# A change to a kernel

A Trainium2 kernel in Tile for eight cores. Each change is traced through the code before it is run; then its result is given, and at the end why.

## The inputs

From the reference program:

~~~python
kernel_name = 'mk_flamingo_gated_d1_seqx_r2_9602ef'
~~~

The reference program's inputs, by name, type and shape, before any split over the cores:

~~~text
x: bfloat16 [4, 1024, 1024]
ctx_1024: bfloat16 [4, 1024, 512]
g_xattn: bfloat16 [1]
g_ffn: bfloat16 [1]
L0_xattn_Wq: bfloat16 [128, 512]
L0_xattn_bq: bfloat16 [128]
L0_xattn_Wk: bfloat16 [128, 512]
L0_xattn_bk: bfloat16 [128]
L0_ffn_W: bfloat16 [1024, 1024]
L0_ffn_b: bfloat16 [1024]
L0_ffn_lora_A: bfloat16 [8, 16, 1024]
L0_ffn_lora_B: bfloat16 [8, 1024, 16]
L0_ffn_gate_w: bfloat16 [8, 1024]
L0_ffn_gate_b: bfloat16 [8]
~~~

## The kernel

This version passes the check below.

~~~python
import concourse.bass as bass
import concourse.tile as tile
from concourse import mybir
from concourse.libnrt import (
    PhysicalAddress,
    get_dma_mask_from_physical,
    logical_to_physical_core_id,
)
from concourse.masks import make_identity
BF = mybir.dt.bfloat16
F32 = mybir.dt.float32
F32R = mybir.dt.float32r
ALU = mybir.AluOpType
ACTF = mybir.ActivationFunctionType
AX = mybir.AxisListType
POOL = mybir.EngineType.Pool
def input_shard_spec():
    bat = ("core_a", "core_b")
    all8 = ("core_a", "core_b", "hbm")
    return {
        "x": (bat, "hbm", None),
        "ctx_1024": (bat, "hbm", None),
        "L0_ffn_W": (all8, None),
        "L0_ffn_lora_A": (all8, None, None),
        "L0_ffn_lora_B": (None, all8, None),
        "L0_ffn_gate_w": (all8, None),
    }
def _bcast(ap, n):
    return ap.rearrange("(o d) -> o d", o=1).to_broadcast([128, n])
def kernel(tc, ins, outs):
    nc = tc.nc
    out = outs[0]
    x, ctx = ins["x"], ins["ctx_1024"]
    FW = 146
    PB = 8 * FW
    PAY = PB + 128
    pieces = [(lt, 512 * j, 512) for lt in range(3) for j in range(2)]
    pieces += [(3, 256 * j, 256) for j in range(4)]
    NP = len(pieces)
    with (
        tc.sbuf_pool(name="const", bufs=1) as cp,
        tc.sbuf_pool(name="work", bufs=2) as wp,
        tc.sbuf_pool(name="small", bufs=4) as sp,
        tc.psum_pool(name="pst", bufs=2) as pst,
    ):
        KT_own = cp.tile([128, 512], F32R, name="KT_own")
        KT_sib = cp.tile([128, 512], F32R, name="KT_sib")
        PT_own = [cp.tile([128, 2, 8, 128], BF, name=f"PT_own{i}") for i in range(2)]
        PT_sib = [cp.tile([128, 2, 8, 128], BF, name=f"PT_sib{i}") for i in range(2)]
        pay = cp.tile([128, PAY], BF, name="pay")
        WT = cp.tile([128, 8, PAY], BF, name="WT")
        ots = [cp.tile([128, pieces[i][2]], BF, name=f"ot{i}") for i in range(NP)]
        recv = [cp.tile([128, 7, pieces[i][2]], BF, name=f"recv{i}") for i in range(NP)]
        nc.scalar.preload_act_table_set("natural_log_exp_and_others")
        ctx_sb = cp.tile([128, 4, 512], BF, name="ctx_sb")
        ctx_v = ctx.rearrange("b (t p) c -> p (b t) c", p=128)
        wqk = cp.tile([128, 2, 512], BF, name="wqk")
        bqk = cp.tile([128, 2], BF, name="bqk")
        gts = cp.tile([128, 2], BF, name="gts")
        x_sb = cp.tile([128, 4, 2, 512], BF, name="x_sb")
        W_sb = cp.tile([128, 1024], BF, name="W_sb")
        ag = cp.tile([17, 1024], BF, name="ag")
        lb = cp.tile([128, 8, 16], BF, name="lb")
        b_sb = cp.tile([128, 1024], BF, name="b_sb")
        gb_sb = cp.tile([128, 8], BF, name="gb_sb")
        ident = cp.tile([128, 128], BF, name="ident")
        warm = cp.tile([128, 512], BF, name="warm")
        eps = cp.tile([128, 1], F32, name="eps")
        iota8 = cp.tile([128, 8], F32, name="iota8")
        bg = cp.tile([128, 1024], F32, name="bg")
        x1 = [cp.tile([128, 1024], F32, name=f"x1_{i}") for i in range(4)]
        wT = cp.tile([128, 2, 4, 128], BF, name="wT")
        cT = cp.tile([128, 2, 4, 256], BF, name="cT")
        QT = cp.tile([128, 512], F32R, name="QT")
        bqf = cp.tile([128, 2], F32, name="bqf")
        th = cp.tile([128, 2], F32, name="th")
        ng1 = cp.tile([128, 1], F32, name="ng1")
        xT = cp.tile([128, 4, 8, 128], BF, name="xT")
        pay_f = pay[:, 0:PB].rearrange("p (q f) -> p q f", q=8)
        nc.scalar.dma_start(wqk[:, 0], ins["L0_xattn_Wk"][:, :])
        for i in range(2):
            nc.sync.dma_start(ctx_sb[:, 2 * i : 2 * i + 2], ctx_v[:, 2 * i : 2 * i + 2])
        nc.scalar.dma_start(wqk[:, 1], ins["L0_xattn_Wq"][:, :])
        make_identity(nc, ident[:])
        with nc.allow_non_contiguous_dma("bias columns"):
            nc.gpsimd.dma_start(bqk[:, 0:1], ins["L0_xattn_bk"].rearrange("(d o) -> d o", o=1))
            nc.gpsimd.dma_start(bqk[:, 1:2], ins["L0_xattn_bq"].rearrange("(d o) -> d o", o=1))
        nc.gpsimd.dma_start(gts[:, 0:1], _bcast(ins["g_xattn"], 1))
        nc.gpsimd.dma_start(gts[:, 1:2], _bcast(ins["g_ffn"], 1))
        nc.sync.dma_start(W_sb[:], ins["L0_ffn_W"][:, :])
        pid_sp = nc.sync.partition_id()
        h_sp = pid_sp % 2
        x_v = x.rearrange("b (t p) c -> p (b t) c", p=128)
        def load_x(eng, h, u):
            for j in range(2):
                off = h * 512 if j == 0 else 512 - h * 512
                eng.dma_start(x_sb[:, 2 * u : 2 * u + 2, j, :], x_v[:, 2 * u : 2 * u + 2, bass.ds(off, 512)])
        load_x(nc.sync, h_sp, 0)
        nc.sync.dma_start(lb[:], ins["L0_ffn_lora_B"].rearrange("e o r -> o e r"))
        nc.sync.dma_start(ag[0:16], ins["L0_ffn_lora_A"].rearrange("e r d -> (e r) d"))
        nc.sync.dma_start(ag[16:17], ins["L0_ffn_gate_w"][:, :])
        nc.vector.memset(warm[:], 0.0)
        nc.vector.memset(eps[:], 1e-5)
        nc.vector.memset(pay_f[:, :, 145:146], 0.0)
        order = {mybir.EngineType.PE, mybir.EngineType.Activation, mybir.EngineType.DVE, POOL, mybir.EngineType.SP}
        with (
            tc.collective(
                replica_groups=[list(range(8))],
                shared_outs=[KT_sib[:], WT[:]] + [t[:] for t in PT_sib] + [t[:] for t in recv],
                sems=5 + NP,
            ) as cc,
            tc.manual_schedule(engines=order),
        ):
            s_w, s_k, s_p0, s_p1, s_l = cc.sems[:5]
            s_out = cc.sems[5:]
            def route(arm, t):
                me = arm.logical % 8
                ph = logical_to_physical_core_id(
                    arm.logical - me + t, arm.node_id_4, trn_type="TRN2"
                )
                pa = PhysicalAddress.from_phys(ph, node_id=arm.node_id_4)
                return pa, get_dma_mask_from_physical(arm.pa.phys, ph)
            def send_sib(dst, src, sem):
                counts = set()
                for arm in tc.SwitchCoreId([POOL]):
                    pa, mask = route(arm, (arm.logical % 8) ^ 1)
                    cc.remote_dma(
                        dst, src, remote_sem=sem, pid=pa.pnc, routing_id=pa.rid, dma_engine_mask=mask
                    )
                    counts.add(mask.bit_count())
                (n,) = counts
                return n
            def send_out(i, src):
                for arm in tc.SwitchCoreId([POOL]):
                    me = arm.logical % 8
                    if me == 0:
                        total = 0
                        for r in range(1, 8):
                            ph = logical_to_physical_core_id(
                                arm.logical + r, arm.node_id_4, trn_type="TRN2"
                            )
                            total += get_dma_mask_from_physical(ph, arm.pa.phys).bit_count()
                        cc.wait_inc(s_out[i], total, acquire=[recv[i][:]])
                    else:
                        pa, mask = route(arm, 0)
                        cc.remote_dma(
                            recv[i][:, me - 1],
                            src,
                            remote_sem=s_out[i],
                            pid=pa.pnc,
                            routing_id=pa.rid,
                            dma_engine_mask=mask,
                            local_sem=s_l,
                        )
                        if i == NP - 1:
                            cc.wait_inc(
                                s_l,
                                NP * mask.bit_count(),
                                acquire_for_writing=[t[:] for t in ots],
                                block_collective=True,
                            )
            h_dve = nc.vector.partition_id() % 2
            h_act = nc.scalar.partition_id() % 2
            def w_t(j, eng):
                pw = pst.tile([128, 4, 128], BF, name="tp")
                for c in range(4):
                    nc.tensor.transpose(pw[:, c], wqk[:, j, c * 128 : (c + 1) * 128], ident[:])
                if eng == 0:
                    nc.vector.tensor_copy(wT[:, j], pw[:])
                else:
                    nc.scalar.copy(wT[:, j], pw[:])
            def c_t(g):
                for h in range(2):
                    pc = pss.tile([128, 2, 2, 128], BF, name="ct")
                    for t in range(2):
                        for c in range(2):
                            cc_ = (2 * h + c) * 128
                            nc.tensor.transpose(pc[:, c, t], ctx_sb[:, 2 * g + t, cc_ : cc_ + 128], ident[:])
                    nc.vector.tensor_copy(cT[:, g, 2 * h : 2 * h + 2], pc[:].rearrange("p c t n -> p c (t n)"))
            def proj(pk, j, src, dst, g, eng):
                for c in range(4):
                    nc.tensor.matmul(pk[:], wT[:, j, c], src(c), start=(c == 0), stop=(c == 3))
                d = dst[:, g * 256 : (g + 1) * 256]
                if eng == 0:
                    nc.vector.tensor_scalar(
                        out=d, in0=pk[:], scalar1=bqf[:, j : j + 1], scalar2=None, op0=ALU.add
                    )
                else:
                    nc.scalar.activation(d, pk[:], ACTF.Identity, bias=bqf[:, j : j + 1], scale=1.0)
            def proj_k(g):
                pk = psm.tile([128, 256], F32, name="mm")
                proj(pk, 0, lambda c: cT[:, g, c], KT_own, g, 1 - g)
            def proj_q(g):
                pk = pst.tile([128, 256], F32, name="tp")
                proj(pk, 1, lambda c: cT[:, g, c], QT, g, g)
            with (
                tc.psum_pool(name="psk", bufs=2, reuse_waits="tile") as psm,
                tc.psum_pool(name="pss", bufs=4, reuse_waits="tile") as pss,
            ):
                wps = psm.tile([128, 512], F32, name="mm")
                for i in range(5):
                    nc.tensor.matmul(wps[:], warm[:, 0:128], warm[:], start=True, stop=True)
                c_t(0)
                w_t(0, 0)
                c_t(1)
                nc.vector.tensor_copy(bqf[:], bqk[:])
                proj_k(0)
                proj_k(1)
                w_t(1, 1)
                n_p = send_sib(KT_sib[:], KT_own[:], s_k)
                proj_q(0)
                proj_q(1)
                nc.scalar.activation(th[:], gts[:], ACTF.Exp, scale=2.0)
                nc.vector.tensor_scalar_add(th[:], th[:], 1.0)
                nc.vector.reciprocal(th[:], th[:])
                nc.vector.tensor_scalar(out=th[:], in0=th[:], scalar1=-2.0, scalar2=1.0, op0=ALU.mult, op1=ALU.add)
                nc.vector.tensor_scalar(out=ng1[:], in0=th[:, 0:1], scalar1=-1.0, scalar2=None, op0=ALU.mult)
                load_x(nc.scalar, h_act, 1)
                cc.wait_inc(s_k, n_p, acquire=[KT_sib[:]])
                nc.gpsimd.dma_start(b_sb[:], _bcast(ins["L0_ffn_b"], 1024))
                nc.gpsimd.dma_start(gb_sb[:], _bcast(ins["L0_ffn_gate_b"], 8))
            def x_t(j, u):
                pt = pst.tile([128, 2, 4, 128], BF, name="tp")
                for t in range(2):
                    for k in range(4):
                        nc.tensor.transpose(
                            pt[:, t, k], x_sb[:, 2 * u + t, j, k * 128 : (k + 1) * 128], ident[:]
                        )
                return pt
            def x_e(j, u, pt, eng):
                dst = xT[:, 2 * u : 2 * u + 2, 4 * j : 4 * j + 4]
                if eng == 0:
                    nc.vector.tensor_copy(dst, pt)
                else:
                    nc.scalar.copy(dst, pt)
            def pay_w():
                pwt = pst.tile([128, 8, 128], BF, name="tp")
                for q in range(8):
                    nc.tensor.transpose(pwt[:, q], W_sb[:, q * 128 : (q + 1) * 128], ident[:])
                return pwt
            def pay_t():
                pt = pst.tile([128, 272], BF, name="tp")
                pag = pt[:, 0:144].rearrange("p (q f) -> p q f", q=8)
                for q in range(8):
                    nc.tensor.transpose(pag[:, q, 0:17], ag[:, q * 128 : (q + 1) * 128], ident[0:17, 0:17])
                nc.tensor.transpose(pt[:, 144:272], lb[:].rearrange("p e r -> p (e r)"), ident[:])
                return pag, pt[:, 144:272]
            def pay_evac(pwt, pag, plb):
                nc.scalar.activation(pay_f[:, :, 0:128], pwt[:], ACTF.Copy, scale=th[:, 1:2])
                nc.scalar.copy(pay_f[:, :, 128:145], pag[:, :, 0:17])
                nc.scalar.activation(pay[:, PB:PAY], plb, ACTF.Copy, scale=th[:, 1:2])
            def pay_send():
                return cc.remote_dma_broadcast_einops(
                    WT[:], pay[:], remote_sem=s_w, repeat="R p f -> S p R f"
                )
            def xm_mm(lt, j, pm, gs=(0, 1)):
                PT = (PT_own, PT_sib)[j]
                for g in gs:
                    for k in range(8):
                        nc.tensor.matmul(
                            pm[:, g * 256 : (g + 1) * 256].rearrange("p (a b) -> p a b", a=2),
                            xT[:, lt, k],
                            PT[g][:, :, (k + 4 * j) % 8],
                            start=(k == 0),
                            stop=(k == 7),
                        )
            xmv, xrs = {}, {}
            def x_mean_act(lt):
                mv = sp.tile([128, 2], F32, name="mva")
                scr = wp.tile([128, 1024], BF, name="x1n")
                nc.scalar.activation(
                    scr[:], x_sb[:, lt].rearrange("p a b -> p (a b)"), ACTF.Copy, scale=-1.0 / 1024,
                    accum_out=mv[:, 1:2],
                )
                xmv[lt] = mv
            def x_var_act(lt):
                mv = xmv[lt]
                ss = sp.tile([128, 1], F32, name="ss")
                scr = wp.tile([128, 1024], BF, name="x1n")
                nc.scalar.activation(
                    scr[:], x_sb[:, lt].rearrange("p a b -> p (a b)"), ACTF.Square, bias=mv[:, 1:2],
                    scale=1.0, accum_out=ss[:],
                )
                rs = sp.tile([128, 1], F32, name="rsa")
                nc.scalar.activation(rs[:], ss[:], ACTF.Ln, bias=eps[:], scale=1.0 / 1024)
                nc.scalar.activation(rs[:], rs[:], ACTF.Exp, scale=-0.5)
                nc.scalar.activation(mv[:, 0:1], mv[:, 1:2], ACTF.Copy, scale=-1.0)
                xrs[lt] = rs
            with tc.psum_pool(name="psb", bufs=3, reuse_waits="tile") as psb:
                pes, nms, Ps, sms, pts = {}, {}, {}, {}, {}
                def e_own(qt):
                    pes[qt] = psb.tile([128, 2, 512], F32, name="big")
                    q0 = QT[:, qt * 128 : (qt + 1) * 128]
                    nc.tensor.matmul(pes[qt][:, 0], q0, KT_own[:], start=True, stop=True)
                def e_sib(qt):
                    q0 = QT[:, qt * 128 : (qt + 1) * 128]
                    nc.tensor.matmul(pes[qt][:, 1], q0, KT_sib[:], start=True, stop=True)
                def mx_own(qt):
                    nms[qt] = sp.tile([128, 2], F32, name="nm")
                    nc.vector.tensor_reduce(
                        out=nms[qt][:, 0:1], in_=pes[qt][:, 0], axis=AX.X, op=ALU.max, negate=True
                    )
                def mx_sib(qt):
                    nc.vector.tensor_reduce(
                        out=nms[qt][:, 1:2], in_=pes[qt][:, 1], axis=AX.X, op=ALU.max, negate=True
                    )
                    nc.vector.tensor_tensor(
                        out=nms[qt][:, 0:1], in0=nms[qt][:, 0:1], in1=nms[qt][:, 1:2], op=ALU.min
                    )
                def mx_all(qt):
                    nms[qt] = sp.tile([128, 2], F32, name="nm")
                    nc.vector.tensor_reduce(
                        out=nms[qt][:, 0:1], in_=pes[qt][:], axis=AX.XY, op=ALU.max, negate=True
                    )
                def exp(qt):
                    P = wp.tile([128, 1024], BF, name="P")
                    sm = sp.tile([128, 1], F32, name="sm")
                    nc.scalar.activation(
                        P[:], pes[qt][:].rearrange("p a b -> p (a b)"), ACTF.Exp, bias=nms[qt][:, 0:1], scale=1.0,
                        accum_out=sm[:],
                    )
                    Ps[qt], sms[qt] = P, sm
                def nrm(qt):
                    sc = sp.tile([128, 1], F32, name="sc")
                    nc.vector.reciprocal(sc[:], sms[qt][:])
                    nc.vector.tensor_scalar(
                        out=Ps[qt][:], in0=Ps[qt][:], scalar1=sc[:], scalar2=th[:, 0:1], op0=ALU.mult, op1=ALU.mult
                    )
                def p_t(qt):
                    pt = pst.tile([128, 8, 128], BF, name="tp")
                    for k in range(8):
                        nc.tensor.transpose(pt[:, k], Ps[qt][:, k * 128 : (k + 1) * 128], ident[:])
                    pts[qt] = pt
                def p_e(qt, eng):
                    dst = PT_own[qt // 2][:, qt % 2]
                    if eng == 0:
                        nc.vector.tensor_copy(dst, pts[qt][:])
                    else:
                        nc.scalar.copy(dst, pts[qt][:])
                e_own(0)
                e_own(1)
                mx_own(0)
                mx_own(1)
                e_own(2)
                x0 = x_t(0, 0)
                x_e(0, 0, x0[:], 1)
                pwt = pay_w()
                plds = pay_t()
                e_sib(0)
                e_sib(1)
                e_sib(2)
                mx_sib(0)
                mx_own(2)
                mx_sib(1)
                pay_evac(pwt, *plds)
                x0 = x_t(1, 0)
                exp(0)
                mx_sib(2)
                exp(1)
                nrm(0)
                p_t(0)
                e_own(3)
                e_sib(3)
                x_e(1, 0, x0[:], 0)
                exp(2)
                nrm(1)
                p_t(1)
                mx_all(3)
                p_e(0, 0)
                xu = psb.tile([128, 2, 2, 4, 128], BF, name="big")
                for j in range(2):
                    for t in range(2):
                        for k in range(4):
                            nc.tensor.transpose(
                                xu[:, j, t, k], x_sb[:, 2 + t, j, k * 128 : (k + 1) * 128], ident[:]
                            )
                exp(3)
                p_e(1, 0)
                send_sib(PT_sib[0][:], PT_own[0][:], s_p0)
                nrm(2)
                p_t(2)
                p_e(2, 1)
                nrm(3)
                p_t(3)
                p_e(3, 0)
                send_sib(PT_sib[1][:], PT_own[1][:], s_p1)
                n_w = pay_send()
                x_mean_act(0)
                x_var_act(0)
                x_e(0, 1, xu[:, 0], 1)
                x_e(1, 1, xu[:, 1], 1)
            nc.gpsimd.iota(
                iota8[:], [[1, 8]], base=0, channel_multiplier=0, allow_small_or_imprecise_dtypes=True
            )
            nc.gpsimd.tensor_scalar(
                out=bg[:], in0=b_sb[:], scalar1=th[:, 1:2], scalar2=0.0, op0=ALU.mult, op1=ALU.add
            )
            cc.wait_inc(s_p0, n_p, acquire=[PT_sib[0][:]])
            cc.wait_inc(s_p1, n_p, acquire=[PT_sib[1][:]])
            cc.wait_inc(s_w, n_w, acquire=[WT[:]])
            def stats(src, tag):
                st = sp.tile([128, 2, 6], F32, name="st" + tag)
                for j in range(2):
                    nc.vector.bn_stats(st[:, j], src[:, 512 * j : 512 * j + 512])
                mv = sp.tile([128, 2], F32, name="mv" + tag)
                nc.vector.bn_aggr(mv[:], st[:].rearrange("p a b -> p (a b)"))
                rs = sp.tile([128, 1], F32, name="rs" + tag)
                nc.scalar.activation(rs[:], mv[:, 1:2], ACTF.Ln, bias=eps[:], scale=1.0)
                nc.scalar.activation(rs[:], rs[:], ACTF.Exp, scale=-0.5)
                return mv, rs
            xnb, st1, x1bs, X1Ts, xgTs = {}, {}, {}, {}, {}
            def x_stats(lt):
                xmv[lt], xrs[lt] = stats(x_sb[:, lt].rearrange("p a b -> p (a b)"), "x")
            def xm_ev(lt, j, pm):
                cols = bass.ds(h_dve * 512 if j == 0 else 512 - h_dve * 512, 512)
                nc.vector.scalar_tensor_tensor(
                    out=x1[lt][:, cols], in0=pm[:], scalar=xrs[lt][:], in1=x_sb[:, lt, j], op0=ALU.mult, op1=ALU.add
                )
                if j == 0:
                    st1[lt] = sp.tile([128, 2, 6], F32, name="st1")
                nc.vector.bn_stats(st1[lt][:, j], x1[lt][:, cols])
            def xm(lt, j):
                pm = psm.tile([128, 512], F32, name="mm")
                xm_mm(lt, j, pm)
                xm_ev(lt, j, pm)
            def ln(lt):
                mv = sp.tile([128, 2], F32, name="mv1")
                nc.vector.bn_aggr(mv[:], st1[lt][:].rearrange("p a b -> p (a b)"))
                rs = sp.tile([128, 1], F32, name="rs1")
                nc.scalar.activation(rs[:], mv[:, 1:2], ACTF.Ln, bias=eps[:], scale=1.0)
                nc.scalar.activation(rs[:], rs[:], ACTF.Exp, scale=-0.5)
                nm = sp.tile([128, 1], F32, name="nm1")
                nc.vector.tensor_scalar(out=nm[:], in0=mv[:, 0:1], scalar1=-1.0, scalar2=None, op0=ALU.mult)
                nc.scalar.activation(nm[:], nm[:], ACTF.Copy, scale=rs[:])
                nb = sp.tile([128, 1], F32, name="nb")
                nc.vector.tensor_scalar(
                    out=nb[:], in0=xmv[lt][:, 0:1], scalar1=xrs[lt][:], scalar2=ng1[:], op0=ALU.mult, op1=ALU.mult
                )
                xnb[lt] = nb
                x1n = wp.tile([128, 1024], BF, name="x1n")
                x1b = cp.tile([128, 1024], F32, name=f"x1b{lt}")
                st1[lt] = (x1n,)
                x1bs[lt] = x1b
                nc.scalar.activation(x1n[:, 0:512], x1[lt][:, 0:512], ACTF.Identity, bias=nm[:], scale=rs[:])
                nc.vector.tensor_scalar(
                    out=x1n[:, 512:1024], in0=x1[lt][:, 512:1024],
                    scalar1=mv[:, 0:1], scalar2=rs[:], op0=ALU.subtract, op1=ALU.mult,
                )
            def addb(lt):
                nc.gpsimd.tensor_tensor(out=x1bs[lt][:], in0=x1[lt][:], in1=bg[:], op=ALU.add)
            def x1_t(lt):
                pt = pst.tile([128, 8, 128], BF, name="tp")
                for k in range(8):
                    nc.tensor.transpose(pt[:, k], st1[lt][0][:, k * 128 : (k + 1) * 128], ident[:])
                X1T = wp.tile([128, 8, 128], BF, name="X1T")
                nc.scalar.copy(X1T[:], pt[:])
                X1Ts[lt] = X1T
            def xa(lt):
                pxa = pso.tile([128, 8, 17], F32, name="pxa", bufs=1)
                for k in range(8):
                    nc.tensor.matmul(
                        pxa[:], X1Ts[lt][:, k], WT[:, :, k * FW + 128 : k * FW + 145], start=(k == 0), stop=(k == 7)
                    )
                lg = sp.tile([128, 8], F32, name="lg")
                nc.vector.tensor_tensor(out=lg[:], in0=pxa[:, :, 16], in1=gb_sb[:], op=ALU.add)
                m8 = sp.tile([128, 8], F32, name="m8")
                i8 = sp.tile([128, 8], mybir.dt.uint32, name="i8")
                nc.vector.max_with_indices(m8[:], i8[:], lg[:])
                i2 = sp.tile([128, 2], F32, name="i2")
                nc.vector.tensor_copy(i2[:], i8[:, 0:2])
                e = sp.tile([128, 1], F32, name="e")
                nc.scalar.activation(e[:], m8[:, 0:1], ACTF.Exp, bias=m8[:, 1:2], scale=-1.0)
                gb = sp.tile([128, 8], F32, name="gb")
                nc.vector.tensor_scalar(
                    out=gb[:], in0=iota8[:], scalar1=i2[:, 1:2], scalar2=e[:], op0=ALU.is_equal, op1=ALU.mult
                )
                ga = sp.tile([128, 8], F32, name="ga")
                nc.vector.scalar_tensor_tensor(
                    out=ga[:], in0=iota8[:], scalar=i2[:, 0:1], in1=gb[:], op0=ALU.is_equal, op1=ALU.add
                )
                den = sp.tile([128, 1], F32, name="den")
                nc.vector.tensor_scalar_add(den[:], e[:], 1.0)
                nc.vector.reciprocal(den[:], den[:])
                xg = sp.tile([128, 8, 16], BF, name="xg")
                nc.vector.scalar_tensor_tensor(
                    out=xg[:], in0=pxa[:, :, 0:16], scalar=den[:],
                    in1=ga[:].unsqueeze(2).to_broadcast([128, 8, 16]), op0=ALU.mult, op1=ALU.mult,
                )
                xgTs[lt] = xg
            def xg_t(lt):
                pg = pst.tile([128, 128], BF, name="tp")
                nc.tensor.transpose(pg[:], xgTs[lt][:].rearrange("p e r -> p (e r)"), ident[:])
                xgT = sp.tile([128, 128], BF, name="xgT")
                nc.vector.tensor_copy(xgT[:], pg[:])
                xgTs[lt] = xgT
            pos = {}
            def w_mm(i, ks=range(8)):
                lt, c0, cw = pieces[i]
                r0, nr = c0 // 128, cw // 128
                if ks[0] == 0:
                    po = pso.tile([128, 512], F32, name="po")
                    pos[i] = (po, po[:, 0:cw].rearrange("p (a b) -> p a b", a=nr))
                for k in ks:
                    nc.tensor.matmul(
                        pos[i][1], X1Ts[lt][:, k], WT[:, r0 : r0 + nr, k * FW : k * FW + 128],
                        start=(k == 0), stop=False,
                    )
            def w_out(i, ev=True):
                lt, c0, cw = pieces[i]
                r0, nr = c0 // 128, cw // 128
                nc.tensor.matmul(pos[i][1], xgTs[lt][:], WT[:, r0 : r0 + nr, PB:PAY], start=False, stop=True)
                if ev:
                    w_ev(i)
            def w_ev(i):
                lt, c0, cw = pieces[i]
                ot = ots[i]
                nc.vector.scalar_tensor_tensor(
                    out=ot[:], in0=pos[i][0][:, 0:cw], scalar=xnb[lt][:], in1=x1bs[lt][:, c0 : c0 + cw],
                    op0=ALU.add, op1=ALU.add,
                )
                send_out(i, ot[:])
                ov = out.rearrange("b (h t p) c -> t p (b h) c", h=2, p=128)[lt]
                cols = slice(c0, c0 + cw)
                nc.sync.dma_start(ov[:, 0, cols], ot[:], cond=(pid_sp == 0))
                nc.sync.dma_start(ov[:, 1:8, cols], recv[i][:], cond=(pid_sp == 0))
            with (
                tc.psum_pool(name="psm", bufs=2, reuse_waits="tile") as psm,
                tc.psum_pool(name="pso", bufs=3, reuse_waits="tile") as pso,
            ):
                x_stats(1)
                xm(0, 0)
                x_mean_act(2)
                x_var_act(2)
                xm(1, 0)
                xm(0, 1)
                ln(0)
                addb(0)
                x_mean_act(3)
                x_var_act(3)
                xm(2, 0)
                xm(1, 1)
                x1_t(0)
                ln(1)
                addb(1)
                pm3 = psm.tile([128, 512], F32, name="mm")
                xm_mm(3, 0, pm3)
                xa(0)
                w_mm(0)
                x1_t(1)
                w_mm(1, range(0, 1))
                xg_t(0)
                w_mm(1, range(1, 3))
                xm_ev(3, 0, pm3)
                w_out(0)
                xm(2, 1)
                ln(2)
                addb(2)
                w_mm(1, range(3, 8))
                w_out(1)
                xa(1)
                w_mm(2)
                x1_t(2)
                w_mm(3, range(0, 1))
                xg_t(1)
                w_mm(3, range(1, 3))
                w_out(2)
                xm(3, 1)
                ln(3)
                addb(3)
                w_mm(3, range(3, 8))
                w_out(3)
                xa(2)
                w_mm(4)
                x1_t(3)
                w_mm(5, range(0, 1))
                xg_t(2)
                w_mm(5, range(1, 3))
                w_out(4)
                w_mm(5, range(3, 8))
                w_out(5)
                xa(3)
                w_mm(6)
                w_mm(7)
                w_mm(8, range(0, 2))
                xg_t(3)
                w_mm(8, range(2, 5))
                w_out(6)
                w_out(7)
                w_mm(8, range(5, 8))
                w_out(8)
                w_mm(9)
                w_out(9)
~~~

## The check

Each version is built for the chip and then run in the instruction-level simulator with its race detector on. The run must end, and the outputs must be finite and agree with the reference within bounds. A version can fail by a data race, a semaphore race, a deadlock, NaN or inf, wrong values, a read of memory that it has not written, or a refusal by the build. The simulator fills memory that was never written with NaN and refuses most reads of bytes that still belong to an earlier tile. Tile gives a tile its slot at its first write; tiles of one tag take their slots in the order in which the code first writes them, while other ready work may be reordered; a deadlock over slots is found when the kernel is built.

## Change 1, to the kernel above

~~~diff
--- before.py
+++ after.py
@@ -84,9 +84,10 @@
         make_identity(nc, ident[:])
         with nc.allow_non_contiguous_dma("bias columns"):
             nc.gpsimd.dma_start(bqk[:, 0:1], ins["L0_xattn_bk"].rearrange("(d o) -> d o", o=1))
-            nc.gpsimd.dma_start(bqk[:, 1:2], ins["L0_xattn_bq"].rearrange("(d o) -> d o", o=1))
         nc.gpsimd.dma_start(gts[:, 0:1], _bcast(ins["g_xattn"], 1))
         nc.gpsimd.dma_start(gts[:, 1:2], _bcast(ins["g_ffn"], 1))
+        with nc.allow_non_contiguous_dma("bias columns"):
+            nc.gpsimd.dma_start(bqk[:, 1:2], ins["L0_xattn_bq"].rearrange("(d o) -> d o", o=1))
         nc.sync.dma_start(W_sb[:], ins["L0_ffn_W"][:, :])
         pid_sp = nc.sync.partition_id()
         h_sp = pid_sp % 2
@@ -189,10 +190,22 @@
                     nc.scalar.activation(d, pk[:], ACTF.Identity, bias=bqf[:, j : j + 1], scale=1.0)
             def proj_k(g):
                 pk = psm.tile([128, 256], F32, name="mm")
-                proj(pk, 0, lambda c: cT[:, g, c], KT_own, g, 1 - g)
+                proj(pk, 0, lambda c: cT[:, g, c], KT_own, g, 0)
             def proj_q(g):
-                pk = pst.tile([128, 256], F32, name="tp")
+                pk = psm.tile([128, 256], F32, name="mm")
                 proj(pk, 1, lambda c: cT[:, g, c], QT, g, g)
+            def pay_w():
+                pwt = pst.tile([128, 8, 128], BF, name="tp")
+                for q in range(8):
+                    nc.tensor.transpose(pwt[:, q], W_sb[:, q * 128 : (q + 1) * 128], ident[:])
+                return pwt
+            def pay_t():
+                pt = pst.tile([128, 272], BF, name="tp")
+                pag = pt[:, 0:144].rearrange("p (q f) -> p q f", q=8)
+                for q in range(8):
+                    nc.tensor.transpose(pag[:, q, 0:17], ag[:, q * 128 : (q + 1) * 128], ident[0:17, 0:17])
+                nc.tensor.transpose(pt[:, 144:272], lb[:].rearrange("p e r -> p (e r)"), ident[:])
+                return pag, pt[:, 144:272]
             with (
                 tc.psum_pool(name="psk", bufs=2, reuse_waits="tile") as psm,
                 tc.psum_pool(name="pss", bufs=4, reuse_waits="tile") as pss,
@@ -203,18 +216,19 @@
                 c_t(0)
                 w_t(0, 0)
                 c_t(1)
-                nc.vector.tensor_copy(bqf[:], bqk[:])
+                nc.vector.tensor_copy(bqf[:, 0:1], bqk[:, 0:1])
                 proj_k(0)
+                w_t(1, 1)
                 proj_k(1)
-                w_t(1, 1)
                 n_p = send_sib(KT_sib[:], KT_own[:], s_k)
-                proj_q(0)
-                proj_q(1)
+                pwt = pay_w()
                 nc.scalar.activation(th[:], gts[:], ACTF.Exp, scale=2.0)
                 nc.vector.tensor_scalar_add(th[:], th[:], 1.0)
                 nc.vector.reciprocal(th[:], th[:])
                 nc.vector.tensor_scalar(out=th[:], in0=th[:], scalar1=-2.0, scalar2=1.0, op0=ALU.mult, op1=ALU.add)
-                nc.vector.tensor_scalar(out=ng1[:], in0=th[:, 0:1], scalar1=-1.0, scalar2=None, op0=ALU.mult)
+                nc.vector.tensor_copy(bqf[:, 1:2], bqk[:, 1:2])
+                proj_q(0)
+                proj_q(1)
                 load_x(nc.scalar, h_act, 1)
                 cc.wait_inc(s_k, n_p, acquire=[KT_sib[:]])
                 nc.gpsimd.dma_start(b_sb[:], _bcast(ins["L0_ffn_b"], 1024))
@@ -233,20 +247,9 @@
                     nc.vector.tensor_copy(dst, pt)
                 else:
                     nc.scalar.copy(dst, pt)
-            def pay_w():
-                pwt = pst.tile([128, 8, 128], BF, name="tp")
-                for q in range(8):
-                    nc.tensor.transpose(pwt[:, q], W_sb[:, q * 128 : (q + 1) * 128], ident[:])
-                return pwt
-            def pay_t():
-                pt = pst.tile([128, 272], BF, name="tp")
-                pag = pt[:, 0:144].rearrange("p (q f) -> p q f", q=8)
-                for q in range(8):
-                    nc.tensor.transpose(pag[:, q, 0:17], ag[:, q * 128 : (q + 1) * 128], ident[0:17, 0:17])
-                nc.tensor.transpose(pt[:, 144:272], lb[:].rearrange("p e r -> p (e r)"), ident[:])
-                return pag, pt[:, 144:272]
-            def pay_evac(pwt, pag, plb):
+            def pay_evac_w(pwt):
                 nc.scalar.activation(pay_f[:, :, 0:128], pwt[:], ACTF.Copy, scale=th[:, 1:2])
+            def pay_evac_t(pag, plb):
                 nc.scalar.copy(pay_f[:, :, 128:145], pag[:, :, 0:17])
                 nc.scalar.activation(pay[:, PB:PAY], plb, ACTF.Copy, scale=th[:, 1:2])
             def pay_send():
@@ -304,8 +307,9 @@
                     nc.vector.tensor_reduce(
                         out=nms[qt][:, 1:2], in_=pes[qt][:, 1], axis=AX.X, op=ALU.max, negate=True
                     )
-                    nc.vector.tensor_tensor(
-                        out=nms[qt][:, 0:1], in0=nms[qt][:, 0:1], in1=nms[qt][:, 1:2], op=ALU.min
+                def comb(qt):
+                    nc.gpsimd.tensor_scalar(
+                        out=nms[qt][:, 0:1], in0=nms[qt][:, 0:1], scalar1=nms[qt][:, 1:2], scalar2=None, op0=ALU.min
                     )
                 def mx_all(qt):
                     nms[qt] = sp.tile([128, 2], F32, name="nm")
@@ -321,11 +325,14 @@
                     )
                     Ps[qt], sms[qt] = P, sm
                 def nrm(qt):
+                    nc.vector.tensor_scalar(
+                        out=Ps[qt][:], in0=Ps[qt][:], scalar1=sms[qt][:], scalar2=th[:, 0:1],
+                        op0=ALU.mult, op1=ALU.mult,
+                    )
+                def rcp(qt):
                     sc = sp.tile([128, 1], F32, name="sc")
                     nc.vector.reciprocal(sc[:], sms[qt][:])
-                    nc.vector.tensor_scalar(
-                        out=Ps[qt][:], in0=Ps[qt][:], scalar1=sc[:], scalar2=th[:, 0:1], op0=ALU.mult, op1=ALU.mult
-                    )
+                    sms[qt] = sc
                 def p_t(qt):
                     pt = pst.tile([128, 8, 128], BF, name="tp")
                     for k in range(8):
@@ -340,33 +347,39 @@
                 e_own(0)
                 e_own(1)
                 mx_own(0)
+                e_own(2)
                 mx_own(1)
-                e_own(2)
                 x0 = x_t(0, 0)
+                plds = pay_t()
+                pay_evac_w(pwt)
                 x_e(0, 0, x0[:], 1)
-                pwt = pay_w()
-                plds = pay_t()
+                pay_evac_t(*plds)
                 e_sib(0)
                 e_sib(1)
                 e_sib(2)
                 mx_sib(0)
+                comb(0)
                 mx_own(2)
                 mx_sib(1)
-                pay_evac(pwt, *plds)
-                x0 = x_t(1, 0)
+                comb(1)
                 exp(0)
                 mx_sib(2)
+                comb(2)
                 exp(1)
+                rcp(0)
+                e_own(3)
+                e_sib(3)
                 nrm(0)
                 p_t(0)
-                e_own(3)
-                e_sib(3)
-                x_e(1, 0, x0[:], 0)
+                mx_all(3)
+                rcp(1)
                 exp(2)
+                p_e(0, 0)
                 nrm(1)
                 p_t(1)
-                mx_all(3)
-                p_e(0, 0)
+                rcp(2)
+                exp(3)
+                p_e(1, 0)
                 xu = psb.tile([128, 2, 2, 4, 128], BF, name="big")
                 for j in range(2):
                     for t in range(2):
@@ -374,17 +387,22 @@
                             nc.tensor.transpose(
                                 xu[:, j, t, k], x_sb[:, 2 + t, j, k * 128 : (k + 1) * 128], ident[:]
                             )
-                exp(3)
-                p_e(1, 0)
-                send_sib(PT_sib[0][:], PT_own[0][:], s_p0)
                 nrm(2)
                 p_t(2)
+                x10 = psb.tile([128, 2, 2, 4, 128], BF, name="big")
+                for t in range(2):
+                    for k in range(4):
+                        nc.tensor.transpose(x10[:, 0, t, k], x_sb[:, t, 1, k * 128 : (k + 1) * 128], ident[:])
                 p_e(2, 1)
+                rcp(3)
                 nrm(3)
+                send_sib(PT_sib[0][:], PT_own[0][:], s_p0)
                 p_t(3)
                 p_e(3, 0)
+                x_e(1, 0, x10[:, 0], 0)
                 send_sib(PT_sib[1][:], PT_own[1][:], s_p1)
                 n_w = pay_send()
+                nc.vector.tensor_scalar(out=ng1[:], in0=th[:, 0:1], scalar1=-1.0, scalar2=None, op0=ALU.mult)
                 x_mean_act(0)
                 x_var_act(0)
                 x_e(0, 1, xu[:, 0], 1)
~~~

### Trace

1. The diff, hunk by hunk.
 - The `bqk[:, 1:2]` load moves behind the two `gts` loads on the gpsimd queue.
 - `proj_k` always evacuates on VectorE. `proj_q` takes its PSUM from `psm` tag "mm" instead of `pst` tag "tp". `pay_w` and `pay_t` are defined earlier.
 - `bqf` is filled one column at a time, `w_t(1, 1)` comes before `proj_k(1)`, `pwt = pay_w()` is issued in the first scope, and the `ng1` write leaves.
 - `pay_evac` splits into `pay_evac_w` and `pay_evac_t`.
 - The min in `mx_sib` becomes `comb(qt)` on gpsimd; the reciprocal in `nrm` becomes `rcp(qt)`.
 - The attention sequence is reordered, tile `x10` is added on tag "big", the second `x_t` call disappears, `send_sib` of `PT_own[0]` moves down, and `ng1` is written after `pay_send()`.

2. Names and closures. `proj_q` reads `psm`, which is bound in the `psk` scope where both calls stand. `pay_w` reads `pst`, `W_sb` and `ident`, all bound earlier. `pwt` stays bound until `pay_evac_w(pwt)`, and `pay_evac_t(*plds)` receives the two views returned by `pay_t`. Every name resolves.

3. Bias columns. `proj_k` reads `bqf[:, 0:1]`, written by `tensor_copy(bqf[:, 0:1], bqk[:, 0:1])` before `proj_k(0)`. `proj_q` reads `bqf[:, 1:2]`, written immediately before `proj_q(0)`. Each copy reads a column that one DMA fills, and Tile adds the wait for that load. No column is read early.

4. PSUM in the first scope. `pst` holds 2 banks, "mm" 2 and "ct" 4, in all 8. The "mm" sequence is wps, k0, k1, q0, q1. A [128, 256] fp32 tile takes 1 KiB, padded to one bank.
 - k1 reuses the slot of wps, which nobody reads after its five matmuls. q0 reuses k0's slot after the VectorE evacuation, and q1 reuses k1's.
 - On VectorE the evacuations run k0, k1, then the `th` operations, the `bqf` copy, and q0. The `th` operations wait only for ScalarE's Exp of `gts`, which follows the copy of `w_t(1, 1)`. That copy needs only PE transposes of `wqk`. The chain goes forward.

5. Tag "tp", with two slots A and B. Written order: w_t(0) in A, w_t(1) in B, pwt in A, x0 in B, pay_t in A, p_t(0) in B, p_t(1) in A, p_t(2) in B, p_t(3) in A.
 - Question: `plds = pay_t()` is written before `pay_evac_w(pwt)`, whose read must release A. Is that a cycle?
 - PE stops at the pay_t transposes. ScalarE's next work is `pay_evac_w(pwt)`, which needs pwt's eight earlier transposes, `th` and `pay`; none comes from pay_t. Then `x_e(0, 0, x0[:], 1)` frees B. The release runs on another engine and has no edge from the waiting write, so there is no cycle.
 - p_t(0) needs `x_e` of x0 and p_t(1) needs `pay_evac_t`; both precede `exp(0)` on ScalarE. p_t(2) needs `p_e(0, 0)`, and p_t(3) needs `p_e(1, 0)`; both stand earlier in the code. Later, x1_t(0) needs `p_e(2, 1)`.

6. Tag "big", three slots of 4 KiB, 6 banks. The order is pes0, pes1, pes2, pes3, xu, x10.
 - pes3 starts at `e_own(3)`, behind `exp(0)`, the last read of pes0. xu follows `exp(1)` for pes1. x10 takes pes2's slot after `exp(2)`.
 - x10 is 2·2·4·128 bf16, or 4096 bytes. Only `x10[:, 0]`, 2048 bytes in the first bank, is written. `x_e(1, 0, x10[:, 0], 0)` reads exactly that half: [128, 2, 4, 128] into `xT[:, 0:2, 4:8]`. The unwritten half is never read. The source is x_sb tokens 0 and 1 with j = 1, the same data as the removed `x_t(1, 0)`.
 - The x10 transposes and the VectorE copy touch the same bank, but the copy depends on all eight transposes.

7. SBUF rotation. Tag "P" has 2 slots. `exp(2)` overwrites P0 after `p_t(0)`, and `exp(3)` overwrites P1 after `p_t(1)`; both come earlier in the code. Tags "nm", "sm" and "sc" make four tiles each with `bufs=4`. For each qt, `rcp` follows `exp` and precedes `nrm`: rcp(0) after exp(0), rcp(1) after exp(1), rcp(2) after exp(2), rcp(3) after exp(3). Since `sms[qt] = sc`, `nrm` multiplies by the reciprocal, not by the raw sum.

8. The new GpSimd operation. `comb` computes `nms[:, 0:1]` = min with the [P, 1] fp32 scalar `nms[:, 1:2]`.
 - All operands come from an SBUF pool, so the ban on GpSimd in PSUM, which the Trainium skill states, is not touched.
 - Both columns are already negated maxima, so the min gives the joint negated maximum. comb(0), comb(1) and comb(2) precede the `exp` that reads them; qt 3 uses `mx_all`, which covers both halves.
 - Input and output lie on the same partitions, and both neighbours in the data flow are on other engines: VectorE writes and ScalarE reads, with waits set by Tile.
 - `scalar2=None` with one op is used by the kernel on VectorE; the printed gpsimd call gives two ops. The builder's default is not printed; no line speaks against it.

9. Could `comb` block the POOL queue? POOL runs the KT send, `wait_inc(s_k, n_p, ...)`, two loads, the three combs, then the PT sends. comb needs `mx_sib`, which needs `e_sib`, which needs KT_sib from the wait already passed. KT_own is sent before that by every core. No core's comb depends on a PT or WT arrival, so there is no cross-core cycle.

10. VectorE order late: nrm(0), mx_all(3), rcp(1), p_e(0), nrm(1), rcp(2), p_e(1), nrm(2), rcp(3), nrm(3), p_e(3), x_e. rcp(2) waits for exp(2), which needs p_t(0) and comb(2). rcp(3) waits for exp(3), which needs p_t(1) and mx_all(3). Everything awaited stands earlier; PE reaches p_t(1) without a later VectorE step.

11. Sends and payload. `send_sib(PT_sib[0][:], PT_own[0][:], s_p0)` still follows `p_e(0, 0)` and `p_e(1, 0)`. `pay` columns 0:128, 128:145, 145 (memset) and PB:PAY are all written before `pay_send()`. Semaphores, counts and send order are unaltered.

12. `ng1` is read first in `ln`, as `scalar2=ng1[:]`. Its write after `pay_send()` precedes `ln(0)`, and `th` is final by then. `xT` half j = 1 is first read by `xm_mm`, after its copy.

13. Weighing. The suspicions over slots, aliasing and moved reads all close. The riskiest new access is `comb` on GpSimd, closed by its SBUF-only operands and its place before `exp`; next is pay_t waiting on pwt, closed by `pay_evac_w(pwt)` being independent of pay_t. What is left is the unprinted builder check of a one-op gpsimd `tensor_scalar`. The forecast is a pass.

Verdict before the run: it passes the check (chance of passing: 84 in 100).

### Result

The version passed the check.

## Why change 1 passed

A near version deadlocked:

~~~text
concourse.bass_interp.DeadlockException: Deadlock detected!
Tile tp_864 (needed by I-865, InstMatmult from kernel.py::334) is waiting for a slot of tag 'tp' (without tag= or offset=, a tile's tag is its name) of pool 'pst' (bufs=2); all of that tag's slots are held by tp_831, tp_843.
Tile P_875 (needed by I-877, InstActivation from kernel.py::321) is waiting for a slot of tag 'P' (without tag= or offset=, a tile's tag is its name) of pool 'work' (bufs=2); all of that tag's slots are held by P_852, P_857.
If the tiles on a line above must be live at the same time, raise bufs= for their tag or give some of them another tag.
[cut]
~~~

From that version to this one (the hunks that bear on the fault; 2 others are left out):

~~~diff
--- before.py
+++ after.py
@@ -346,29 +351,34 @@
                 mx_own(1)
                 x0 = x_t(0, 0)
+                plds = pay_t()
                 pay_evac_w(pwt)
                 x_e(0, 0, x0[:], 1)
-                mx_own(2)
+                pay_evac_t(*plds)
                 e_sib(0)
                 e_sib(1)
                 e_sib(2)
                 mx_sib(0)
-                plds = pay_t()
+                comb(0)
+                mx_own(2)
                 mx_sib(1)
-                x0 = x_t(1, 0)
+                comb(1)
                 exp(0)
                 mx_sib(2)
+                comb(2)
                 exp(1)
-                nrm(0)
+                rcp(0)
                 e_own(3)
                 e_sib(3)
+                nrm(0)
                 p_t(0)
                 mx_all(3)
+                rcp(1)
                 exp(2)
                 p_e(0, 0)
                 nrm(1)
                 p_t(1)
+                rcp(2)
                 exp(3)
                 p_e(1, 0)
-                send_sib(PT_sib[0][:], PT_own[0][:], s_p0)
                 xu = psb.tile([128, 2, 2, 4, 128], BF, name="big")
                 for j in range(2):
@@ -380,11 +390,16 @@
                 nrm(2)
                 p_t(2)
+                x10 = psb.tile([128, 2, 2, 4, 128], BF, name="big")
+                for t in range(2):
+                    for k in range(4):
+                        nc.tensor.transpose(x10[:, 0, t, k], x_sb[:, t, 1, k * 128 : (k + 1) * 128], ident[:])
                 p_e(2, 1)
-                x_e(1, 0, x0[:], 0)
+                rcp(3)
                 nrm(3)
+                send_sib(PT_sib[0][:], PT_own[0][:], s_p0)
                 p_t(3)
                 p_e(3, 0)
+                x_e(1, 0, x10[:, 0], 0)
                 send_sib(PT_sib[1][:], PT_own[1][:], s_p1)
-                pay_evac_t(*plds)
                 n_w = pay_send()
                 nc.vector.tensor_scalar(out=ng1[:], in0=th[:, 0:1], scalar1=-1.0, scalar2=None, op0=ALU.mult)
~~~

The easiest place to break is tag "tp", with `bufs=2`. The deciding rule comes from the message: a tile waits while all slots of its tag are held. The second part comes from the code: under `tc.manual_schedule(engines=order)` each engine listed keeps the written order.

In the near version `plds = pay_t()` and `x0 = x_t(1, 0)` took both slots before `p_t(0)`. Their last readers stood far later: `pay_evac_t(*plds)` on ScalarE, behind `exp(2)` and `exp(3)`, and `x_e(1, 0, x0[:], 0)` on VectorE, behind `p_e(0, 0)`, which needs `p_t(0)`. The numbers of the message fit that order: after `tp_864` come eight transposes, then the `nm` tile and the reduce of `mx_all(3)`, then `P_875`, the `sm` tile and I-877. So `tp_864` is `p_t(0)`, and `tp_831` and `tp_843` are the two holders. `P_875` is the P tile of `exp(2)`: `P_852` and `P_857` stay held because `p_t(0)` and `p_t(1)` have not read them. That closes the circle.

Here `x_e(0, 0, x0[:], 1)` and `pay_evac_t(*plds)` both precede `exp(0)`, so both slots come free before `p_t(0)` and `p_t(1)`. The j = 1 transposes moved to `x10` on tag "big", whose slot `exp(2)` releases; `x_e(1, 0, x10[:, 0], 0)` can then stay late without holding a "tp" slot.

The trace in hindsight. The forecast was right. Step 5 decided it: it lists nine "tp" tiles over two slots and finds no cycle; the recount agrees. Step 6 closes the "big" side: 4096 bytes per tile, with `x10` in the slot of pes2 after `exp(2)`.

Step 9 is false: "POOL runs the KT send, `wait_inc(s_k, n_p, ...)`" and "the wait already passed". `wait_inc` there executes nothing; the reads of `KT_sib` in `e_sib` carry the wait. Its conclusion stands, since `comb` depends on `e_sib` through `mx_sib`.

Steps 8 and 13 left the builder's view of a one-op gpsimd `tensor_scalar` open; the result settles that it builds. Chip behaviour is not run.

To carry over. When work is reordered around a two-slot PSUM tag on engines held in written order, list the tag's tiles in order of first write and check that each holder's last reader does not stand, on its engine, behind work that needs the waiting tile.
